# A change to a kernel

A Trainium2 kernel in raw Bass. Each change is traced through the code before it is run; then its result is given, and at the end why.

## The inputs

The reference program's inputs, by name, type and shape:

~~~text
x: float32 [1, 16, 2048, 2048]
L0_conv_qw1: float32 [1, 2048, 1, 2, 16]
L0_conv_qw2: float32 [1, 2048, 1, 2, 16]
L0_conv_kw1: float32 [1, 2048, 1, 2, 16]
L0_conv_kw2: float32 [1, 2048, 1, 2, 16]
L0_conv_qdd: float32 [1, 2048, 1, 16]
L0_conv_kdd: float32 [1, 2048, 1, 16]
L0_conv_w: float32 [1, 16, 16]
L1_conv_qw1: float32 [1, 2048, 1, 2, 16]
L1_conv_qw2: float32 [1, 2048, 1, 2, 16]
L1_conv_kw1: float32 [1, 2048, 1, 2, 16]
L1_conv_kw2: float32 [1, 2048, 1, 2, 16]
L1_conv_qdd: float32 [1, 2048, 1, 16]
L1_conv_kdd: float32 [1, 2048, 1, 16]
L1_conv_w: float32 [1, 16, 16]
L2_conv_w: float32 [1, 16, 16]
L2_conv_qw1: float32 [1, 2048, 1, 2, 16]
L2_conv_qw2: float32 [1, 2048, 1, 2, 16]
L2_conv_kw1: float32 [1, 2048, 1, 2, 16]
L2_conv_kw2: float32 [1, 2048, 1, 2, 16]
L2_conv_qdd: float32 [1, 2048, 1, 16]
L2_conv_kdd: float32 [1, 2048, 1, 16]
L3_conv_qw1: float32 [1, 2048, 1, 2, 16]
L3_conv_qw2: float32 [1, 2048, 1, 2, 16]
L3_conv_kw1: float32 [1, 2048, 1, 2, 16]
L3_conv_kw2: float32 [1, 2048, 1, 2, 16]
L3_conv_qdd: float32 [1, 2048, 1, 16]
L3_conv_kdd: float32 [1, 2048, 1, 16]
L3_conv_w: float32 [1, 16, 16]
~~~

## The kernel

This version passes the check below.

~~~python
from contextlib import ExitStack
import concourse.bass as bass
from concourse import mybir
F32 = mybir.dt.float32
ALU = mybir.AluOpType
ACT = mybir.ActivationFunctionType
P = 128
C = 16
L = 4
RANK = 2
T = S = 2048
G8 = P // C
TC = 256
SC = P
TG = TC // G8
SG = SC // G8
CHUNKS = T // TC
PAIRS = S // SC // 2
FREE = C * TC
BANK = 512
UNITS = FREE // BANK
AG = BANK // P
BG = BANK // TC
MIX_BANKS = 4
BX_BANKS = 2
TR_BANKS = 2
STAGE = 4
DMA = 16
HALF = 16
A_UNITS = L * TG // HALF
RAW = HALF * C * RANK
COEF = HALF * (RANK + 1)
KS = 2 * RANK * C + C
POOL_C = 12
HK_OPS = RANK * (C - 1)
K2_OPS = RANK * C - POOL_C - 1
V_SLOTS = 4
B_STEPS, A_STEPS = 4, 5
class Step:
    def __init__(self, it, k, ch, pr, first=False, last=False, chunk_end=False):
        self.it, self.k, self.ch, self.pr = it, k, ch, pr
        self.first, self.last, self.chunk_end = first, last, chunk_end
        self.has_m, self.has_e = not (last and k == 4), not first
        self.m_slot, self.e_slot = k % 2, (k + 1) % 2
        self.m_layer = 0 if k in (0, 1, 4) else 2
        self.e_layer = 1 if k in (1, 2) else 3
        self.parity = k % 2
        self.tr_extra = UNITS * {0: 0, 1: 0, 2: 1, 3: 3, 4: 5}[k]
    def count(self, per_step, extra=0):
        return self.it * (4 * per_step) + (per_step * self.k + extra)
    def transposed(self, extra=0):
        return self.it * (6 * UNITS) + (self.tr_extra + extra)
    def pairs(self, per_pair, extra=0):
        return self.it * per_pair + extra
def build_program(nc, x_t, x_s, q_second, q_coef, k_second, k_coef, k_scalars, w, shapes, out):
    with ExitStack() as ctx:
        def sb(name, cols):
            return ctx.enter_context(nc.sbuf_tensor(name, [P, cols], F32))
        def sem(name):
            return ctx.enter_context(nc.semaphore(name))
        by_t = [sb(f"by_t{x}", FREE) for x in "ab"]
        by_s = [sb(f"by_s{x}", FREE) for x in "ab"]
        pixels = [sb(f"pixels{x}", FREE) for x in "ab"]
        stage = sb("stage", STAGE * BANK)
        a_table = [sb(f"a_table{l}", TG * P) for l in range(L)]
        b_table = [sb(f"b_table{j}", SG * P) for j in range(2)]
        b_second = [sb(f"b_second{j}", RAW) for j in range(2)]
        b_coef = [sb(f"b_coef{j}", COEF) for j in range(2)]
        a_second = [sb(f"a_second{j}", RAW) for j in range(2)]
        a_coef = [sb(f"a_coef{j}", COEF) for j in range(2)]
        rank_terms = sb("rank_terms", RAW)
        diag_terms = sb("diag_terms", HALF * C)
        compact = sb("compact", HALF * C)
        hk = sb("hk", 2 * RANK * TC)
        v = sb("v", V_SLOTS * TC)
        kscal = [sb(f"kscal{j}", KS) for j in range(2)]
        w_eye = sb("w_eye", L * C)
        consts = sb("consts", P + 2 * G8 + 2 * C)
        ident = consts[:, 0:P]
        same_t = consts[:, P:P + G8]
        same_s = consts[:, P + G8:P + 2 * G8]
        eye_t = consts[:, P + 2 * G8:P + 2 * G8 + C]
        eye_s = consts[:, P + 2 * G8 + C:]
        mix_psum = [ctx.enter_context(nc.psum_tensor(f"mix_psum{i}", [P, BANK], F32)) for i in range(MIX_BANKS)]
        bx_psum = [ctx.enter_context(nc.psum_tensor(f"bx_psum{i}", [P, BANK], F32)) for i in range(BX_BANKS)]
        tr_psum = [ctx.enter_context(nc.psum_tensor(f"tr_psum{i}", [P, BANK], F32)) for i in range(TR_BANKS)]
        consts_in = sem("consts_in")
        by_t_in = [sem(f"by_t_in_{x}") for x in "ab"]
        by_s_in = [sem(f"by_s_in_{x}") for x in "ab"]
        by_s_moved = [sem(f"by_s_moved_{x}") for x in "ab"]
        bx_moved = [sem(f"bx_moved{j}") for j in range(STAGE)]
        stored = [sem(f"stored_{x}") for x in "ab"]
        b_raw_in = [sem(f"b_raw_in{j}") for j in range(2)]
        a_raw_in = [sem(f"a_raw_in{j}") for j in range(2)]
        kscal_in = [sem(f"kscal_in{j}") for j in range(2)]
        transposed = sem("transposed")
        bx_ready = sem("bx_ready")
        mixed = sem("mixed")
        by_t_copied = sem("by_t_copied")
        bx_staged = sem("bx_staged")
        hk_begun = sem("hk_begun")
        scaled = sem("scaled")
        v_ready = sem("v_ready")
        hk_added = sem("hk_added")
        added = sem("added")
        k2_added = sem("k2_added")
        v_added = sem("v_added")
        e_complete = sem("e_complete")
        w_eye_ready = sem("w_eye_ready")
        a_table_step = sem("a_table_step")
        b_table_step = sem("b_table_step")
        b_built = sem("b_built")
        a_built = sem("a_built")
        block = ctx.enter_context(nc.Block())
        def channel(slot, c):
            return pixels[slot][:, c * TC:(c + 1) * TC]
        def pixel_unit(slot, u):
            return pixels[slot][:, :].rearrange("s (q g) -> s q g", g=TG)[:, :, u * AG:(u + 1) * AG]
        def hk_of(step, i):
            j = step.parity * RANK + i
            return hk[:, j * TC:(j + 1) * TC]
        def k1(step, i, c):
            j = i * C + c
            return kscal[step.parity][:, j:j + 1]
        def k2(step, i, c):
            j = (RANK + i) * C + c
            return kscal[step.parity][:, j:j + 1]
        def kdd(step, c):
            return kscal[step.parity][:, 2 * RANK * C + c:2 * RANK * C + c + 1]
        def for_all_steps(eng, body, prologue):
            prologue()
            def pair(ch, pr, chunk_end=False, last=False):
                it = eng.snap(ch * PAIRS + pr) if not (isinstance(ch, int) and isinstance(pr, int)) else ch * PAIRS + pr
                for k in (1, 2, 3, 4):
                    body(Step(it, k, ch, pr, last=last, chunk_end=chunk_end))
            with eng.Fori(0, CHUNKS - 1) as ch:
                with eng.Fori(0, PAIRS - 1) as pr:
                    pair(ch, pr)
                pair(ch, PAIRS - 1, chunk_end=True)
            with eng.Fori(0, PAIRS - 1) as pr:
                pair(CHUNKS - 1, pr)
            pair(CHUNKS - 1, PAIRS - 1, last=True)
        step0 = Step(0, 0, 0, 0, first=True)
        @block.sync
        def _(sp):
            def load_by_t(slot, it):
                nc.sync.dma_start(by_t[slot][:, :], x_t[bass.ds(it * 2 + slot, 1)].rearrange("a p f -> (a p) f")
                                  ).then_inc(by_t_in[slot], DMA)
            def load_by_s(slot, it):
                nc.sync.dma_start(by_s[slot][:, :], x_s[bass.ds(it * 2 + slot, 1)].rearrange("a p f -> (a p) f")
                                  ).then_inc(by_s_in[slot], DMA)
            def load_b_raw(parity, half_layer, slot, pr):
                j = (pr * 2 + slot) * 2 + half_layer
                src = k_second[bass.ds(j, 1)].rearrange("a s f -> (a s) f").unsqueeze(1).to_broadcast([G8, C, RAW])
                nc.sync.dma_start(b_second[parity][:, :], src).then_inc(b_raw_in[parity], DMA)
                nc.sync.dma_start(b_coef[parity][:, :], k_coef[bass.ds(j, 1)].rearrange("a p f -> (a p) f")
                                  ).then_inc(b_raw_in[parity], DMA)
            def load_kscal(parity, half_layer, slot, pr):
                j = (pr * 2 + slot) * 2 + half_layer
                nc.sync.dma_start(kscal[parity][:, :], k_scalars[bass.ds(j, 1)].rearrange("a p f -> (a p) f")
                                  ).then_inc(kscal_in[parity], DMA)
            def move_bx(st):
                m = st.m_slot
                for u in range(UNITS):
                    sp.wait_ge(bx_staged, st.count(UNITS, u + 1))
                    for h in range(BG):
                        g = u * BG + h
                        src = stage[:, (u % STAGE) * BANK + h * TC:(u % STAGE) * BANK + (h + 1) * TC]
                        dst = pixels[m][g * G8:(g + 1) * G8, :].rearrange("s (c t) -> s c t", c=C)
                        nc.sync.dma_start(dst, src).then_inc(bx_moved[u % STAGE], DMA)
            def move_by_s(st):
                e = st.e_slot
                for g in range(SG):
                    src = pixels[e][g * G8:(g + 1) * G8, :].rearrange("s (c t) -> s c t", c=C)
                    nc.sync.dma_start(by_s[e][:, g * TC:(g + 1) * TC], src).then_inc(by_s_moved[e], DMA)
            def body(st):
                k = st.k
                nxt = 0 if st.chunk_end or st.last else st.pr + 1
                raw = {1: (1, 1, st.pr), 2: (0, 0, nxt), 3: (0, 1, nxt), 4: (1, 0, nxt)}[k]
                if k == 1 or (k <= 3 and not st.last):
                    sp.wait_ge(b_built, st.count(1, 1))
                    load_b_raw(st.parity, *raw)
                if not (st.last and k == 4):
                    src = {1: (0, 1, st.pr), 2: (1, 0, st.pr), 3: (1, 1, st.pr), 4: (0, 0, nxt)}[k]
                    sp.wait_ge(hk_added, st.count(HK_OPS, 1 - HK_OPS))
                    load_kscal(1 - st.parity, *src)
                if k == 3 and not st.last:
                    sp.wait_ge(bx_ready, st.count(UNITS))
                    load_by_s(0, st.it + 1)
                if k == 4 and not st.last:
                    sp.wait_ge(bx_ready, st.count(UNITS))
                    load_by_s(1, st.it + 1)
                    sp.wait_ge(stored[0], st.pairs(DMA, DMA))
                    load_by_t(0, st.it + 1)
                if st.has_m:
                    move_bx(st)
                sp.wait_ge(e_complete, st.count(1))
                e = st.e_slot
                if st.e_layer == 1:
                    move_by_s(st)
                else:
                    nc.sync.dma_start(out[bass.ds(st.it * 2 + e, 1)].rearrange("a p f -> (a p) f"),
                                      pixels[e][:, :]).then_inc(stored[e], DMA)
                if k == 4 and not st.last:
                    load_by_t(1, st.it + 1)
                if k == 4:
                    sp.wait_ge(stored[1], st.pairs(DMA, DMA))
                    if st.last:
                        sp.wait_ge(stored[0], st.pairs(DMA, DMA))
                    else:
                        load_b_raw(st.parity, *raw)
            def prologue():
                nc.sync.dma_start(consts[:, :], shapes).then_inc(consts_in, DMA)
                nc.sync.dma_start(w_eye[:, :], w.unsqueeze(1).to_broadcast([C, G8, L * C])).then_inc(consts_in, DMA)
                load_b_raw(0, 0, 0, 0)
                load_b_raw(1, 0, 1, 0)
                load_kscal(1, 0, 0, 0)
                load_by_s(0, 0)
                load_by_t(0, 0)
                load_by_s(1, 0)
                load_by_t(1, 0)
                sp.wait_ge(b_built, 1)
                load_b_raw(0, 1, 0, 0)
                move_bx(step0)
            for_all_steps(sp, body, prologue)
        @block.tensor
        def _(pe):
            def transposes(st, slot, first_unit):
                for u in range(UNITS):
                    pe.wait_ge(by_t_copied, st.transposed(first_unit + u + 1))
                    for g in range(AG):
                        src = pixel_unit(slot, u)[:, :, g]
                        last = nc.tensor.matmul(tr_psum[u % TR_BANKS][:, g * P:(g + 1) * P], src, ident,
                                                is_transpose=True, start=True, stop=True)
                    last.then_inc(transposed, 1)
            def b_products(st):
                m = st.m_slot
                if st.m_layer == 0:
                    pe.wait_ge(by_s_in[m], (st.pairs(DMA, DMA * (2 if st.k == 4 else 1))))
                else:
                    pe.wait_ge(by_s_moved[m], st.pairs(SG * DMA, SG * DMA))
                pe.wait_ge(b_built, st.count(1, 1))
                for u in range(UNITS):
                    if not (st.first and u < BX_BANKS):
                        pe.wait_ge(bx_staged, st.count(UNITS, u + 1 - BX_BANKS))
                    for h in range(BG):
                        g = u * BG + h
                        last = nc.tensor.matmul(bx_psum[u % BX_BANKS][:, h * TC:(h + 1) * TC],
                                                b_table[st.parity][:, g * P:(g + 1) * P],
                                                by_s[m][:, g * TC:(g + 1) * TC], start=True, stop=True)
                    last.then_inc(bx_ready, 1)
            def a_products(st, slot, layer, unit0, tr_units):
                for u in range(UNITS):
                    if tr_units is not None:
                        pe.wait_ge(by_t_copied, st.transposed(tr_units + u + 1 + TR_BANKS))
                    if not (st.first and u < MIX_BANKS):
                        pe.wait_ge(added, st.count(2 * UNITS, unit0 + u + 1 - MIX_BANKS))
                    for g in range(AG):
                        j = u * AG + g
                        last = nc.tensor.matmul(mix_psum[u % MIX_BANKS][:, g * P:(g + 1) * P],
                                                by_t[slot][:, j * P:(j + 1) * P],
                                                a_table[layer][:, j * P:(j + 1) * P], start=True, stop=True)
                    last.then_inc(mixed, 1)
            def wait_a_table(st, layer, next_chunk=False):
                pe.wait_ge(a_built, st.ch * A_UNITS + (A_UNITS * next_chunk + 2 * (layer + 1)))
            def body(st):
                pe.wait_ge(added, st.count(2 * UNITS, -UNITS))
                transposes(st, st.e_slot, 0)
                if st.m_layer == 2:
                    pe.wait_ge(e_complete, st.count(1, -1))
                    transposes(st, st.m_slot, UNITS)
                if st.has_m:
                    b_products(st)
                wait_a_table(st, st.e_layer)
                a_products(st, st.e_slot, st.e_layer, -UNITS, 0)
                if st.has_m:
                    wait_a_table(st, st.m_layer, next_chunk=st.chunk_end and st.k == 4)
                    if st.m_layer == 0:
                        pe.wait_ge(by_t_in[st.m_slot], st.pairs(DMA, DMA * (2 if st.k == 4 else 1)))
                    a_products(st, st.m_slot, st.m_layer, 0, UNITS if st.m_layer == 2 else None)
            def prologue():
                pe.wait_ge(consts_in, 2 * DMA)
                b_products(step0)
                wait_a_table(step0, 0)
                pe.wait_ge(by_t_in[0], DMA)
                a_products(step0, 0, 0, 0, None)
            for_all_steps(pe, body, prologue)
        @block.scalar
        def _(act):
            def copy_transposes(st, slot, first_unit, after=None):
                for u in range(UNITS):
                    act.wait_ge(transposed, st.transposed(first_unit + u + 1))
                    nc.scalar.activation(by_t[slot][:, u * BANK:(u + 1) * BANK], tr_psum[u % TR_BANKS][:, :],
                                         ACT.Copy).then_inc(by_t_copied, 1)
                    if after:
                        after(u)
            def stage_bx(st, after=None):
                for u in range(UNITS):
                    act.wait_ge(bx_ready, st.count(UNITS, u + 1))
                    if not (st.first and u < STAGE):
                        act.wait_ge(bx_moved[u % STAGE], st.count(2 * BG * DMA, (u // STAGE) * BG * DMA))
                    nc.scalar.activation(stage[:, (u % STAGE) * BANK:(u % STAGE + 1) * BANK], bx_psum[u % BX_BANKS][:, :],
                                         ACT.Copy).then_inc(bx_staged, 1)
                    if after:
                        after(u)
            def scale_by_kdd(st, c):
                if c:
                    act.wait_ge(hk_added, st.count(HK_OPS, RANK * c - HK_OPS))
                ch = channel(st.e_slot, c)
                nc.scalar.activation(ch, ch, ACT.Copy, scale=kdd(st, c)).then_inc(scaled, 1)
            def body(st):
                act.wait_ge(kscal_in[st.parity], st.pairs(2 * DMA, DMA * {1: 1, 2: 1, 3: 2, 4: 2}[st.k]))
                act.wait_ge(added, st.count(2 * UNITS, -UNITS))
                for i in range(RANK):
                    nc.scalar.activation(hk_of(st, i), channel(st.e_slot, 0), ACT.Copy,
                                         scale=k1(st, i, 0)).then_inc(hk_begun, 1)
                copy_transposes(st, st.e_slot, 0)
                pending = list(range(C))
                def some(n):
                    def run(u):
                        for _ in range(n):
                            if pending:
                                scale_by_kdd(st, pending.pop(0))
                    return run
                if st.m_layer == 2:
                    copy_transposes(st, st.m_slot, UNITS, some(1))
                if st.has_m:
                    stage_bx(st, some(1 if st.m_layer == 2 else 2))
                some(C)(0)
                for c in range(POOL_C):
                    if c == 0:
                        act.wait_ge(hk_added, st.count(HK_OPS))
                    act.wait_ge(v_added, st.count(POOL_C, c + 1 - POOL_C))
                    j = c % V_SLOTS
                    nc.scalar.activation(v[:, j * TC:(j + 1) * TC], hk_of(st, 1), ACT.Copy,
                                         scale=k2(st, 1, c)).then_inc(v_ready, 1)
            def prologue():
                act.sem_inc(by_t_copied, TR_BANKS)
                stage_bx(step0)
            for_all_steps(act, body, prologue)
        @block.vector
        def _(dve):
            def add_mixed(st, slot, unit0, u):
                dve.wait_ge(mixed, st.count(2 * UNITS, unit0 + u + 1))
                dst = pixel_unit(slot, u)
                src = mix_psum[u % MIX_BANKS][:, :].rearrange("s (g q) -> s q g", g=AG)
                nc.vector.tensor_tensor(dst, src, dst, ALU.add).then_inc(added, 1)
            def bx_in_pixels(st):
                for j in range(STAGE):
                    dve.wait_ge(bx_moved[j], st.count(2 * BG * DMA, 2 * BG * DMA))
            def body(st):
                e = st.e_slot
                dve.wait_ge(kscal_in[st.parity], st.pairs(2 * DMA, DMA * {1: 1, 2: 1, 3: 2, 4: 2}[st.k]))
                dve.wait_ge(added, st.count(2 * UNITS, -UNITS))
                for c in range(1, C):
                    for i in range(RANK):
                        j = RANK * (c - 1) + i
                        if c == 1:
                            dve.wait_ge(hk_begun, st.count(RANK, i + 1 - RANK))
                        else:
                            dve.wait_ge(hk_added, st.count(HK_OPS, j - 1 - HK_OPS))
                        nc.vector.scalar_tensor_tensor(out=hk_of(st, i), in0=channel(e, c), scalar=k1(st, i, c),
                                                       in1=hk_of(st, i), op0=ALU.mult, op1=ALU.add
                                                       ).then_inc(hk_added, 1)
                dve.wait_ge(scaled, st.count(C))
                for u in range(UNITS):
                    add_mixed(st, e, -UNITS, u)
                terms = [(c, 0) for c in range(C)] + [(c, 1) for c in range(POOL_C, C)]
                units = list(range(UNITS)) if st.has_m else []
                dve.wait_ge(hk_added, st.count(HK_OPS))
                dve.wait_ge(added, st.count(2 * UNITS))
                for n, (c, i) in enumerate(terms[:-1]):
                    if i == 1:
                        dve.wait_ge(k2_added, st.count(K2_OPS, c + 1 - K2_OPS))
                    nc.vector.scalar_tensor_tensor(out=channel(e, c), in0=hk_of(st, i), scalar=k2(st, i, c),
                                                   in1=channel(e, c), op0=ALU.mult, op1=ALU.add
                                                   ).then_inc(k2_added, 1)
                    if n % 2 and n >= 3 and units:
                        if units[0] == 0:
                            bx_in_pixels(st)
                        add_mixed(st, st.m_slot, 0, units.pop(0))
                for u in units:
                    add_mixed(st, st.m_slot, 0, u)
                dve.wait_ge(k2_added, st.count(K2_OPS))
                dve.wait_ge(v_added, st.count(POOL_C, V_SLOTS))
                c, i = terms[-1]
                nc.vector.scalar_tensor_tensor(out=channel(e, c), in0=hk_of(st, i), scalar=k2(st, i, c),
                                               in1=channel(e, c), op0=ALU.mult, op1=ALU.add).then_inc(e_complete, 1)
            def prologue():
                bx_in_pixels(step0)
                for u in range(UNITS):
                    add_mixed(step0, 0, 0, u)
            for_all_steps(dve, body, prologue)
        @block.gpsimd
        def _(pool):
            def build_compact(second, coef, eye, w, step, before):
                grid = compact[:, :].rearrange("p (g c) -> p g c", c=C)
                diag = diag_terms[:, :].rearrange("p (g c) -> p g c", c=C)
                terms = rank_terms[:, :].rearrange("p (g i c) -> p g i c", i=RANK, c=C)
                nc.gpsimd.tensor_tensor(
                    rank_terms[:, :].rearrange("p (g c) -> p g c", c=C),
                    second[:, :].rearrange("p (g c) -> p g c", c=C),
                    coef[:, 0:HALF * RANK].unsqueeze(2).to_broadcast([P, HALF * RANK, C]), ALU.mult).then_inc(step, 1)
                pool.wait_ge(step, before + 1)
                nc.gpsimd.tensor_tensor(grid, terms[:, :, 0, :], terms[:, :, 1, :], ALU.add).then_inc(step, 1)
                nc.gpsimd.tensor_tensor(
                    diag, eye.unsqueeze(1).to_broadcast([P, HALF, C]),
                    coef[:, HALF * RANK:].unsqueeze(2).to_broadcast([P, HALF, C]), ALU.mult).then_inc(step, 1)
                pool.wait_ge(step, before + 3)
                nc.gpsimd.tensor_tensor(grid, grid, diag, ALU.add).then_inc(step, 1)
                pool.wait_ge(step, before + 4)
                if w is not None:
                    nc.gpsimd.tensor_tensor(grid, grid, w.unsqueeze(1).to_broadcast([P, HALF, C]),
                                            ALU.add).then_inc(step, 1)
                    pool.wait_ge(step, before + 5)
                return grid
            def build_b_table(parity, before):
                grid = build_compact(b_second[parity], b_coef[parity], eye_s, None, b_table_step, before)
                nc.gpsimd.tensor_tensor(
                    b_table[parity][:, :].rearrange("p (g s c) -> p g s c", s=G8, c=C),
                    grid.unsqueeze(2).to_broadcast([P, HALF, G8, C]),
                    same_s.unsqueeze(1).unsqueeze(3).to_broadcast([P, HALF, G8, C]), ALU.mult).then_inc(b_built, 1)
            def build_a_half(layer, half, before):
                build_compact(a_second[half], a_coef[half], eye_t, w_eye[:, layer * C:(layer + 1) * C],
                              a_table_step, before)
                nc.gpsimd.tensor_tensor(
                    a_table[layer][:, half * HALF * P:(half + 1) * HALF * P].rearrange("p (g t) -> p g t", t=G8),
                    compact[:, :].unsqueeze(2).to_broadcast([P, HALF * C, G8]),
                    same_t.unsqueeze(1).to_broadcast([P, HALF * C, G8]), ALU.mult).then_inc(a_built, 1)
            def build_b(st):
                par = 1 - st.parity
                loads = {0: 1, 1: 2, 2: 2, 3: 3, 4: 3}[st.k]
                pool.wait_ge(b_raw_in[par], st.pairs(2 * 2 * DMA, loads * 2 * DMA))
                pool.wait_ge(b_built, st.count(1, 1))
                halves = {1: 0, 2: 0, 3: 2, 4: 4}[st.k] if st.chunk_end else 0
                if st.first:
                    pool.wait_ge(a_built, 2)
                else:
                    pool.wait_ge(a_built, st.ch * A_UNITS + (A_UNITS + halves))
                    pool.wait_ge(bx_ready, st.count(UNITS))
                build_b_table(par, st.count(B_STEPS, B_STEPS))
            def load_a_raw(ch, layer, half):
                j = (ch * L + layer) * 2 + half
                src = q_second[bass.ds(j, 1)].to_broadcast([C, G8, RAW])
                nc.gpsimd.dma_start(a_second[half][:, :], src).then_inc(a_raw_in[half], DMA)
                nc.gpsimd.dma_start(a_coef[half][:, :], q_coef[bass.ds(j, 1)].rearrange("a p f -> (a p) f")
                                    ).then_inc(a_raw_in[half], DMA)
            def build_a(ch, layer, b_tables, free=None):
                for half in range(2):
                    if not (isinstance(ch, int) and ch == 0 and layer == 0):
                        pool.wait_ge(a_built, ch * A_UNITS + (2 * layer + half - 1))
                    load_a_raw(ch, layer, half)
                pool.wait_ge(b_built, b_tables)
                if free is not None:
                    pool.wait_ge(*free)
                for half in range(2):
                    pool.wait_ge(a_raw_in[half], ch * (L * 2 * DMA) + (layer + 1) * 2 * DMA)
                    if half or layer or not (isinstance(ch, int) and ch == 0):
                        pool.wait_ge(a_built, ch * A_UNITS + (2 * layer + half))
                    build_a_half(layer, half, ch * (A_UNITS * A_STEPS) + (2 * layer + half) * A_STEPS)
            def add_v(st):
                for c in range(POOL_C):
                    pool.wait_ge(v_ready, st.count(POOL_C, c + 1 - POOL_C))
                    pool.wait_ge(k2_added, st.count(K2_OPS, c + 1 - K2_OPS))
                    ch = channel(st.e_slot, c)
                    j = c % V_SLOTS
                    term = nc.gpsimd.tensor_tensor(ch, ch, v[:, j * TC:(j + 1) * TC], ALU.add)
                    term.then_inc(v_added, 1)
            def body(st):
                if not (st.last and st.k >= 3):
                    build_b(st)
                add_v(st)
                if st.chunk_end and st.k >= 2:
                    layer = st.k - 2
                    build_a(st.ch + 1, layer, st.count(1, 2), (mixed, st.count(2 * UNITS, -UNITS)))
                    if layer == 2:
                        build_a(st.ch + 1, 3, st.count(1, 2), (mixed, st.count(2 * UNITS)))
            def prologue():
                pool.sem_inc(v_added, V_SLOTS)
                pool.wait_ge(consts_in, 2 * DMA)
                w_rows = w_eye[:, :].rearrange("p (l c) -> p l c", c=C)
                nc.gpsimd.tensor_tensor(w_rows, w_rows, eye_t.unsqueeze(1).to_broadcast([P, L, C]),
                                        ALU.add).then_inc(w_eye_ready, 1)
                pool.wait_ge(b_raw_in[0], 2 * DMA)
                build_b_table(0, 0)
                pool.wait_ge(w_eye_ready, 1)
                build_a(0, 0, 1)
                build_b(step0)
                for layer in (1, 2, 3):
                    build_a(0, layer, 2)
            for_all_steps(pool, body, prologue)
MATMUL_LAYERS, ELEMENT_LAYERS = (0, 2), (1, 3)
def kernel(**inputs):
    import numpy as np
    import concourse.bacc as bacc
    from concourse.bass_utils import run_bass_kernel_spmd
    def per_layer(name):
        return [np.asarray(inputs[f"L{l}_conv_{name}"]) for l in range(L)]
    stiles, halves = S // SC, TG // HALF
    x = np.asarray(inputs["x"]).reshape(C, T, S)
    x_t = x.reshape(C, CHUNKS, G8, TG, stiles, SC).transpose(1, 4, 0, 2, 3, 5).reshape(-1, P, FREE)
    x_s = x.reshape(C, CHUNKS, TC, stiles, SG, G8).transpose(1, 3, 5, 0, 4, 2).reshape(-1, P, FREE)
    q1 = np.stack([a.reshape(CHUNKS, G8, halves, HALF, RANK, C) for a in per_layer("qw1")], 1)
    q2 = np.stack([a.reshape(CHUNKS, G8, halves, HALF, RANK, C) for a in per_layer("qw2")], 1)
    qd = np.stack([a.reshape(CHUNKS, G8, halves, HALF, C) for a in per_layer("qdd")], 1)
    q_second = q2.transpose(0, 1, 3, 2, 4, 5, 6).reshape(-1, G8, RAW)
    q_coef = np.concatenate([q1.transpose(0, 1, 3, 6, 2, 4, 5).reshape(-1, P, HALF * RANK),
                             qd.transpose(0, 1, 3, 5, 2, 4).reshape(-1, P, HALF)], 2)
    k1, k2, kd = per_layer("kw1"), per_layer("kw2"), per_layer("kdd")
    m1 = np.stack([k1[l].reshape(stiles, SG, G8, RANK, C) for l in MATMUL_LAYERS], 1)
    m2 = np.stack([k2[l].reshape(stiles, SG, G8, RANK, C) for l in MATMUL_LAYERS], 1)
    md = np.stack([kd[l].reshape(stiles, SG, G8, C) for l in MATMUL_LAYERS], 1)
    k_second = m2.transpose(0, 1, 3, 2, 4, 5).reshape(-1, G8, RAW)
    k_coef = np.concatenate([m1.transpose(0, 1, 3, 5, 2, 4).reshape(-1, P, SG * RANK),
                             md.transpose(0, 1, 3, 4, 2).reshape(-1, P, SG)], 2)
    k_scalars = np.stack([np.concatenate([k1[l].reshape(stiles, SC, RANK * C), k2[l].reshape(stiles, SC, RANK * C),
                                          kd[l].reshape(stiles, SC, C)], 2) for l in ELEMENT_LAYERS], 1)
    k_scalars = k_scalars.reshape(-1, P, KS)
    w = np.stack([a.reshape(C, C) for a in per_layer("w")], 1).reshape(C, L * C)
    p = np.arange(P)[:, None]
    shapes = np.concatenate([p == np.arange(P), p % G8 == np.arange(G8), p // C == np.arange(G8),
                             p // G8 == np.arange(C), p % C == np.arange(C)], 1).astype(np.float32)
    nc = bacc.Bacc("TRN2", target_bir_lowering=False, num_devices=1)
    arrays, args = {}, []
    for name, a in (("x_t", x_t), ("x_s", x_s), ("q_second", q_second), ("q_coef", q_coef), ("k_second", k_second),
                    ("k_coef", k_coef), ("k_scalars", k_scalars), ("w", w), ("shapes", shapes)):
        arrays[name] = np.ascontiguousarray(a)
        args.append(nc.dram_tensor(name, a.shape, F32, kind="ExternalInput").ap())
    args.append(nc.dram_tensor("out", (CHUNKS * stiles, P, FREE), F32, kind="ExternalOutput").ap())
    build_program(nc, *args)
    result = run_bass_kernel_spmd(nc, [arrays], core_ids=[0]).results[0]["out"]
    return result.reshape(CHUNKS, stiles, SC, C, TC).transpose(3, 0, 4, 1, 2).reshape(1, C, T, S)
~~~

## The check

Each version is built for the chip and then run in the instruction-level simulator with its race detector on. The run must end, and the outputs must be finite and agree with the reference within bounds. A version can fail by a data race, a semaphore race, a deadlock, NaN or inf, wrong values, a read of memory that it has not written, or a refusal by the build. The simulator fills memory that was never written with NaN and refuses most reads of bytes that still belong to an earlier tile.

## Change 1, to the kernel above

~~~diff
--- before.py
+++ after.py
@@ -24,6 +24,7 @@
 MIX_BANKS = 4
 BX_BANKS = 2
 TR_BANKS = 2
+TR_LAG = 3
 STAGE = 4
 DMA = 16
 HALF = 16
@@ -32,8 +33,9 @@
 COEF = HALF * (RANK + 1)
 KS = 2 * RANK * C + C
 POOL_C = 12
-HK_OPS = RANK * (C - 1)
+HK_OPS = RANK * C
 K2_OPS = RANK * C - POOL_C - 1
+EARLY, FM0, FM2, EVERY, SC0, SC2, SCB, SCB2, BM0, BM2, BFIRST, AHEAD = 1, 6, 8, 3, 6, 3, 2, 2, 8, 5, 0, 2
 V_SLOTS = 4
 B_STEPS, A_STEPS = 4, 5
 class Step:
@@ -45,7 +47,8 @@
         self.m_layer = 0 if k in (0, 1, 4) else 2
         self.e_layer = 1 if k in (1, 2) else 3
         self.parity = k % 2
-        self.tr_extra = UNITS * {0: 0, 1: 0, 2: 1, 3: 3, 4: 5}[k]
+        self.tr_extra = UNITS * {0: 0, 1: 1, 2: 2, 3: 4, 4: 6}[k]
+        self.tr_new = UNITS if self.m_layer == 2 else 0
     def count(self, per_step, extra=0):
         return self.it * (4 * per_step) + (per_step * self.k + extra)
     def transposed(self, extra=0):
@@ -87,7 +90,7 @@
         consts_in = sem("consts_in")
         by_t_in = [sem(f"by_t_in_{x}") for x in "ab"]
         by_s_in = [sem(f"by_s_in_{x}") for x in "ab"]
-        by_s_moved = [sem(f"by_s_moved_{x}") for x in "ab"]
+        by_s_moved = [[sem(f"by_s_moved_{x}{u}") for u in range(UNITS)] for x in "ab"]
         bx_moved = [sem(f"bx_moved{j}") for j in range(STAGE)]
         stored = [sem(f"stored_{x}") for x in "ab"]
         b_raw_in = [sem(f"b_raw_in{j}") for j in range(2)]
@@ -98,7 +101,6 @@
         mixed = sem("mixed")
         by_t_copied = sem("by_t_copied")
         bx_staged = sem("bx_staged")
-        hk_begun = sem("hk_begun")
         scaled = sem("scaled")
         v_ready = sem("v_ready")
         hk_added = sem("hk_added")
@@ -172,37 +174,38 @@
                 e = st.e_slot
                 for g in range(SG):
                     src = pixels[e][g * G8:(g + 1) * G8, :].rearrange("s (c t) -> s c t", c=C)
-                    nc.sync.dma_start(by_s[e][:, g * TC:(g + 1) * TC], src).then_inc(by_s_moved[e], DMA)
+                    nc.sync.dma_start(by_s[e][:, g * TC:(g + 1) * TC], src).then_inc(by_s_moved[e][g // BG], DMA)
             def body(st):
                 k = st.k
                 nxt = 0 if st.chunk_end or st.last else st.pr + 1
                 raw = {1: (1, 1, st.pr), 2: (0, 0, nxt), 3: (0, 1, nxt), 4: (1, 0, nxt)}[k]
-                if k == 1 or (k <= 3 and not st.last):
+                if k == 1:
                     sp.wait_ge(b_built, st.count(1, 1))
                     load_b_raw(st.parity, *raw)
-                if not (st.last and k == 4):
-                    src = {1: (0, 1, st.pr), 2: (1, 0, st.pr), 3: (1, 1, st.pr), 4: (0, 0, nxt)}[k]
+                elif k <= 3:
+                    sp.wait_ge(transposed, st.transposed(UNITS))
+                    load_b_raw(st.parity, *raw)
+                src = {1: (0, 1, st.pr), 2: (1, 0, st.pr), 3: (1, 1, st.pr), 4: (0, 0, nxt)}[k]
+                if k < 4:
                     sp.wait_ge(hk_added, st.count(HK_OPS, 1 - HK_OPS))
                     load_kscal(1 - st.parity, *src)
-                if k == 3 and not st.last:
-                    sp.wait_ge(bx_ready, st.count(UNITS))
-                    load_by_s(0, st.it + 1)
-                if k == 4 and not st.last:
-                    sp.wait_ge(bx_ready, st.count(UNITS))
-                    load_by_s(1, st.it + 1)
+                elif not st.last:
                     sp.wait_ge(stored[0], st.pairs(DMA, DMA))
-                    load_by_t(0, st.it + 1)
+                    load_kscal(1 - st.parity, *src)
                 if st.has_m:
                     move_bx(st)
+                if k >= 3 and not st.last:
+                    e = st.e_slot
+                    sp.wait_ge(bx_ready, st.count(UNITS))
+                    load_by_s(e, st.it + 1)
+                    sp.wait_ge(mixed, st.count(2 * UNITS))
+                    load_by_t(e, st.it + 1)
                 sp.wait_ge(e_complete, st.count(1))
-                e = st.e_slot
                 if st.e_layer == 1:
                     move_by_s(st)
                 else:
-                    nc.sync.dma_start(out[bass.ds(st.it * 2 + e, 1)].rearrange("a p f -> (a p) f"),
-                                      pixels[e][:, :]).then_inc(stored[e], DMA)
-                if k == 4 and not st.last:
-                    load_by_t(1, st.it + 1)
+                    nc.sync.dma_start(out[bass.ds(st.it * 2 + st.e_slot, 1)].rearrange("a p f -> (a p) f"),
+                                      pixels[st.e_slot][:, :]).then_inc(stored[st.e_slot], DMA)
                 if k == 4:
                     sp.wait_ge(stored[1], st.pairs(DMA, DMA))
                     if st.last:
@@ -225,22 +228,23 @@
             for_all_steps(sp, body, prologue)
         @block.tensor
         def _(pe):
-            def transposes(st, slot, first_unit):
-                for u in range(UNITS):
-                    pe.wait_ge(by_t_copied, st.transposed(first_unit + u + 1))
-                    for g in range(AG):
-                        src = pixel_unit(slot, u)[:, :, g]
-                        last = nc.tensor.matmul(tr_psum[u % TR_BANKS][:, g * P:(g + 1) * P], src, ident,
-                                                is_transpose=True, start=True, stop=True)
-                    last.then_inc(transposed, 1)
-            def b_products(st):
-                m = st.m_slot
-                if st.m_layer == 0:
+            def transpose_unit(st, slot, first_unit, u):
+                pe.wait_ge(by_t_copied, st.transposed(first_unit + u + 1))
+                for g in range(AG):
+                    src = pixel_unit(slot, u)[:, :, g]
+                    last = nc.tensor.matmul(tr_psum[u % TR_BANKS][:, g * P:(g + 1) * P], src, ident,
+                                            is_transpose=True, start=True, stop=True)
+                last.then_inc(transposed, 1)
+            def b_products(st, before=None, between=None):
+                m, m_layer_2 = st.m_slot, st.m_layer == 2
+                if not m_layer_2:
                     pe.wait_ge(by_s_in[m], (st.pairs(DMA, DMA * (2 if st.k == 4 else 1))))
-                else:
-                    pe.wait_ge(by_s_moved[m], st.pairs(SG * DMA, SG * DMA))
                 pe.wait_ge(b_built, st.count(1, 1))
                 for u in range(UNITS):
+                    if before:
+                        before(u)
+                    if m_layer_2:
+                        pe.wait_ge(by_s_moved[m][u], st.pairs(BG * DMA, BG * DMA))
                     if not (st.first and u < BX_BANKS):
                         pe.wait_ge(bx_staged, st.count(UNITS, u + 1 - BX_BANKS))
                     for h in range(BG):
@@ -249,94 +253,114 @@
                                                 b_table[st.parity][:, g * P:(g + 1) * P],
                                                 by_s[m][:, g * TC:(g + 1) * TC], start=True, stop=True)
                     last.then_inc(bx_ready, 1)
-            def a_products(st, slot, layer, unit0, tr_units):
-                for u in range(UNITS):
-                    if tr_units is not None:
-                        pe.wait_ge(by_t_copied, st.transposed(tr_units + u + 1 + TR_BANKS))
-                    if not (st.first and u < MIX_BANKS):
-                        pe.wait_ge(added, st.count(2 * UNITS, unit0 + u + 1 - MIX_BANKS))
-                    for g in range(AG):
-                        j = u * AG + g
-                        last = nc.tensor.matmul(mix_psum[u % MIX_BANKS][:, g * P:(g + 1) * P],
-                                                by_t[slot][:, j * P:(j + 1) * P],
-                                                a_table[layer][:, j * P:(j + 1) * P], start=True, stop=True)
-                    last.then_inc(mixed, 1)
+                    if between:
+                        between(u)
+            def a_product_unit(st, slot, layer, unit0, tr_unit, u):
+                if tr_unit is not None:
+                    pe.wait_ge(by_t_copied, st.transposed(tr_unit + u + 1 + TR_BANKS))
+                if not (st.first and u < MIX_BANKS):
+                    pe.wait_ge(added, st.count(2 * UNITS, unit0 + u + 1 - MIX_BANKS))
+                for g in range(AG):
+                    j = u * AG + g
+                    last = nc.tensor.matmul(mix_psum[u % MIX_BANKS][:, g * P:(g + 1) * P],
+                                            by_t[slot][:, j * P:(j + 1) * P],
+                                            a_table[layer][:, j * P:(j + 1) * P], start=True, stop=True)
+                last.then_inc(mixed, 1)
             def wait_a_table(st, layer, next_chunk=False):
                 pe.wait_ge(a_built, st.ch * A_UNITS + (A_UNITS * next_chunk + 2 * (layer + 1)))
+            def m_products(st, tr_unit):
+                for u in range(UNITS + TR_LAG):
+                    if u < UNITS:
+                        a_product_unit(st, st.m_slot, st.m_layer, 0, tr_unit, u)
+                    if u >= TR_LAG:
+                        pe.wait_ge(added, st.count(2 * UNITS, u - TR_LAG + 1))
+                        transpose_unit(st, st.m_slot, st.tr_new, u - TR_LAG)
             def body(st):
-                pe.wait_ge(added, st.count(2 * UNITS, -UNITS))
-                transposes(st, st.e_slot, 0)
+                def e_products(units):
+                    for u in units:
+                        a_product_unit(st, st.e_slot, st.e_layer, -UNITS, -UNITS, u)
+                wait_a_table(st, st.e_layer)
+                e_products(range(MIX_BANKS))
+                rest = list(range(MIX_BANKS, UNITS))
+                def some_e_products(count):
+                    e_products([rest.pop(0) for _ in range(min(count, len(rest)))])
                 if st.m_layer == 2:
                     pe.wait_ge(e_complete, st.count(1, -1))
-                    transposes(st, st.m_slot, UNITS)
+                    for u in range(AHEAD):
+                        transpose_unit(st, st.m_slot, 0, u)
+                def transposes(u):
+                    if u + AHEAD < UNITS:
+                        transpose_unit(st, st.m_slot, 0, u + AHEAD)
                 if st.has_m:
-                    b_products(st)
-                wait_a_table(st, st.e_layer)
-                a_products(st, st.e_slot, st.e_layer, -UNITS, 0)
+                    b_products(st, transposes if st.m_layer == 2 else None,
+                               lambda u: some_e_products(1 if u >= (BM2 if st.m_layer == 2 else BM0) else 0))
+                some_e_products(UNITS)
                 if st.has_m:
                     wait_a_table(st, st.m_layer, next_chunk=st.chunk_end and st.k == 4)
                     if st.m_layer == 0:
                         pe.wait_ge(by_t_in[st.m_slot], st.pairs(DMA, DMA * (2 if st.k == 4 else 1)))
-                    a_products(st, st.m_slot, st.m_layer, 0, UNITS if st.m_layer == 2 else None)
+                    m_products(st, 0 if st.m_layer == 2 else None)
             def prologue():
                 pe.wait_ge(consts_in, 2 * DMA)
                 b_products(step0)
                 wait_a_table(step0, 0)
                 pe.wait_ge(by_t_in[0], DMA)
-                a_products(step0, 0, 0, 0, None)
+                m_products(step0, None)
             for_all_steps(pe, body, prologue)
         @block.scalar
         def _(act):
-            def copy_transposes(st, slot, first_unit, after=None):
-                for u in range(UNITS):
-                    act.wait_ge(transposed, st.transposed(first_unit + u + 1))
-                    nc.scalar.activation(by_t[slot][:, u * BANK:(u + 1) * BANK], tr_psum[u % TR_BANKS][:, :],
-                                         ACT.Copy).then_inc(by_t_copied, 1)
-                    if after:
-                        after(u)
-            def stage_bx(st, after=None):
-                for u in range(UNITS):
-                    act.wait_ge(bx_ready, st.count(UNITS, u + 1))
-                    if not (st.first and u < STAGE):
-                        act.wait_ge(bx_moved[u % STAGE], st.count(2 * BG * DMA, (u // STAGE) * BG * DMA))
-                    nc.scalar.activation(stage[:, (u % STAGE) * BANK:(u % STAGE + 1) * BANK], bx_psum[u % BX_BANKS][:, :],
-                                         ACT.Copy).then_inc(bx_staged, 1)
-                    if after:
-                        after(u)
+            def copy_transpose(st, slot, first_unit, u):
+                act.wait_ge(transposed, st.transposed(first_unit + u + 1))
+                nc.scalar.activation(by_t[slot][:, u * BANK:(u + 1) * BANK], tr_psum[u % TR_BANKS][:, :],
+                                     ACT.Copy).then_inc(by_t_copied, 1)
+            def stage_bx(st, u):
+                act.wait_ge(bx_ready, st.count(UNITS, u + 1))
+                if not (st.first and u < STAGE):
+                    act.wait_ge(bx_moved[u % STAGE], st.count(2 * BG * DMA, (u // STAGE) * BG * DMA))
+                nc.scalar.activation(stage[:, (u % STAGE) * BANK:(u % STAGE + 1) * BANK], bx_psum[u % BX_BANKS][:, :],
+                                     ACT.Copy).then_inc(bx_staged, 1)
             def scale_by_kdd(st, c):
-                if c:
-                    act.wait_ge(hk_added, st.count(HK_OPS, RANK * c - HK_OPS))
+                act.wait_ge(hk_added, st.count(HK_OPS, RANK * (c + 1) - HK_OPS))
                 ch = channel(st.e_slot, c)
                 nc.scalar.activation(ch, ch, ACT.Copy, scale=kdd(st, c)).then_inc(scaled, 1)
             def body(st):
                 act.wait_ge(kscal_in[st.parity], st.pairs(2 * DMA, DMA * {1: 1, 2: 1, 3: 2, 4: 2}[st.k]))
-                act.wait_ge(added, st.count(2 * UNITS, -UNITS))
-                for i in range(RANK):
-                    nc.scalar.activation(hk_of(st, i), channel(st.e_slot, 0), ACT.Copy,
-                                         scale=k1(st, i, 0)).then_inc(hk_begun, 1)
-                copy_transposes(st, st.e_slot, 0)
-                pending = list(range(C))
-                def some(n):
-                    def run(u):
-                        for _ in range(n):
-                            if pending:
-                                scale_by_kdd(st, pending.pop(0))
-                    return run
+                channels = list(range(C))
+                def scale_some(count):
+                    for _ in range(min(count, len(channels))):
+                        scale_by_kdd(st, channels.pop(0))
+                scale_some(SC2 if st.m_layer == 2 else SC0)
                 if st.m_layer == 2:
-                    copy_transposes(st, st.m_slot, UNITS, some(1))
+                    for u in range(AHEAD):
+                        copy_transpose(st, st.m_slot, 0, u)
+                        scale_some(1)
                 if st.has_m:
-                    stage_bx(st, some(1 if st.m_layer == 2 else 2))
-                some(C)(0)
-                for c in range(POOL_C):
-                    if c == 0:
-                        act.wait_ge(hk_added, st.count(HK_OPS))
-                    act.wait_ge(v_added, st.count(POOL_C, c + 1 - POOL_C))
-                    j = c % V_SLOTS
-                    nc.scalar.activation(v[:, j * TC:(j + 1) * TC], hk_of(st, 1), ACT.Copy,
-                                         scale=k2(st, 1, c)).then_inc(v_ready, 1)
+                    for u in range(UNITS):
+                        if st.m_layer == 2 and u + AHEAD < UNITS:
+                            copy_transpose(st, st.m_slot, 0, u + AHEAD)
+                        stage_bx(st, u)
+                        scale_some(SCB if st.m_layer == 0 else SCB2)
+                scale_some(C)
+                products = list(range(POOL_C))
+                def multiply_some(count):
+                    for _ in range(min(count, len(products))):
+                        c = products.pop(0)
+                        if c == 0:
+                            act.wait_ge(hk_added, st.count(HK_OPS))
+                        act.wait_ge(v_added, st.count(POOL_C, c + 1 - POOL_C))
+                        j = c % V_SLOTS
+                        nc.scalar.activation(v[:, j * TC:(j + 1) * TC], hk_of(st, 1), ACT.Copy,
+                                             scale=k2(st, 1, c)).then_inc(v_ready, 1)
+                multiply_some(POOL_C)
+                if st.has_m:
+                    for u in range(UNITS):
+                        copy_transpose(st, st.m_slot, st.tr_new, u)
             def prologue():
                 act.sem_inc(by_t_copied, TR_BANKS)
-                stage_bx(step0)
+                for u in range(UNITS):
+                    stage_bx(step0, u)
+                for u in range(UNITS):
+                    copy_transpose(step0, 0, 0, u)
             for_all_steps(act, body, prologue)
         @block.vector
         def _(dve):
@@ -352,40 +376,42 @@
                 e = st.e_slot
                 dve.wait_ge(kscal_in[st.parity], st.pairs(2 * DMA, DMA * {1: 1, 2: 1, 3: 2, 4: 2}[st.k]))
                 dve.wait_ge(added, st.count(2 * UNITS, -UNITS))
+                for i in range(RANK):
+                    nc.vector.tensor_scalar(out=hk_of(st, i), in0=channel(e, 0), scalar1=k1(st, i, 0), scalar2=None,
+                                            op0=ALU.mult).then_inc(hk_added, 1)
                 for c in range(1, C):
                     for i in range(RANK):
-                        j = RANK * (c - 1) + i
-                        if c == 1:
-                            dve.wait_ge(hk_begun, st.count(RANK, i + 1 - RANK))
-                        else:
-                            dve.wait_ge(hk_added, st.count(HK_OPS, j - 1 - HK_OPS))
+                        dve.wait_ge(hk_added, st.count(HK_OPS, RANK * (c - 1) + i + 1 - HK_OPS))
                         nc.vector.scalar_tensor_tensor(out=hk_of(st, i), in0=channel(e, c), scalar=k1(st, i, c),
                                                        in1=hk_of(st, i), op0=ALU.mult, op1=ALU.add
                                                        ).then_inc(hk_added, 1)
                 dve.wait_ge(scaled, st.count(C))
                 for u in range(UNITS):
                     add_mixed(st, e, -UNITS, u)
-                terms = [(c, 0) for c in range(C)] + [(c, 1) for c in range(POOL_C, C)]
-                units = list(range(UNITS)) if st.has_m else []
                 dve.wait_ge(hk_added, st.count(HK_OPS))
                 dve.wait_ge(added, st.count(2 * UNITS))
-                for n, (c, i) in enumerate(terms[:-1]):
-                    if i == 1:
-                        dve.wait_ge(k2_added, st.count(K2_OPS, c + 1 - K2_OPS))
-                    nc.vector.scalar_tensor_tensor(out=channel(e, c), in0=hk_of(st, i), scalar=k2(st, i, c),
-                                                   in1=channel(e, c), op0=ALU.mult, op1=ALU.add
-                                                   ).then_inc(k2_added, 1)
-                    if n % 2 and n >= 3 and units:
-                        if units[0] == 0:
-                            bx_in_pixels(st)
+                def add_term(c, i):
+                    return nc.vector.scalar_tensor_tensor(out=channel(e, c), in0=hk_of(st, i), scalar=k2(st, i, c),
+                                                          in1=channel(e, c), op0=ALU.mult, op1=ALU.add)
+                units = list(range(UNITS)) if st.has_m else []
+                def add_mixed_some(count):
+                    if units and len(units) == UNITS:
+                        bx_in_pixels(st)
+                    for _ in range(min(count, len(units))):
                         add_mixed(st, st.m_slot, 0, units.pop(0))
-                for u in units:
-                    add_mixed(st, st.m_slot, 0, u)
+                for c in range(C):
+                    add_term(c, 0).then_inc(k2_added, 1)
+                    first = FM2 if st.m_layer == 2 else FM0
+                    if c >= first and (c - first) % EVERY == 0:
+                        add_mixed_some(1)
+                for c in range(POOL_C, C - 1):
+                    dve.wait_ge(k2_added, st.count(K2_OPS, c + 1 - K2_OPS))
+                    add_term(c, 1).then_inc(k2_added, 1)
+                    add_mixed_some(EARLY)
                 dve.wait_ge(k2_added, st.count(K2_OPS))
                 dve.wait_ge(v_added, st.count(POOL_C, V_SLOTS))
-                c, i = terms[-1]
-                nc.vector.scalar_tensor_tensor(out=channel(e, c), in0=hk_of(st, i), scalar=k2(st, i, c),
-                                               in1=channel(e, c), op0=ALU.mult, op1=ALU.add).then_inc(e_complete, 1)
+                add_term(C - 1, 1).then_inc(e_complete, 1)
+                add_mixed_some(UNITS)
             def prologue():
                 bx_in_pixels(step0)
                 for u in range(UNITS):
@@ -467,9 +493,11 @@
                     term = nc.gpsimd.tensor_tensor(ch, ch, v[:, j * TC:(j + 1) * TC], ALU.add)
                     term.then_inc(v_added, 1)
             def body(st):
-                if not (st.last and st.k >= 3):
+                if not (st.last and st.k >= 3) and BFIRST:
                     build_b(st)
                 add_v(st)
+                if not (st.last and st.k >= 3) and not BFIRST:
+                    build_b(st)
                 if st.chunk_end and st.k >= 2:
                     layer = st.k - 2
                     build_a(st.ch + 1, layer, st.count(1, 2), (mixed, st.count(2 * UNITS, -UNITS)))
~~~

### Trace

1. Hunks in order.
 - Constants: `TR_LAG = 3`, `HK_OPS` 30 to 32, and a tuple giving EARLY=1, FM0=6, FM2=8, EVERY=3, SC0=6, SC2=3, SCB=SCB2=2, BM0=8, BM2=5, BFIRST=0, AHEAD=2.
 - Step: `tr_extra` in units 0,1,2,4,6, and `tr_new`.
 - Semaphores: `by_s_moved` becomes 2x8, `hk_begun` goes.
 - Sync: b_raw, kscal, by_s and by_t loads wait differently; `move_by_s` increments per unit.
 - PE: e-slot transposes move into the previous step's `m_products`; m-slot transposes interleave with `b_products`.
 - ACT: the hk start is gone; scaling and copies are reordered.
 - DVE: `tensor_scalar` starts hk; the m adds are respread and `e_complete` comes earlier.
 - Pool: `add_v` runs before `build_b`.

2. Transpose counts. UNITS is 8. Step 0 makes 8, step 1 makes 8, steps 2 and 3 make 16 each, step 4 makes 8. The bases are 0, 8, 16, 32, 48. The end of step 4 is 56, and the next k=1 base is 48+8=56. The e products wait for `st.transposed(-UNITS + u + 1 + TR_BANKS)`, which is the previous step's new unit u plus the two initial increments. The counts agree.

3. Bank reuse in `tr_psum`. At step 2 the first new transpose waits for `by_t_copied` at base+8+1. Less the initial 2, copies 0..6 are done, and unit 6 was the last user of bank 0. Ordered.

4. Does a copy overwrite `by_t` before its product reads it? In `m_products`, unit v is transposed after `added >= count(16, v+1)`. That add waited for `mixed` of product v, the reader of the same 512 columns. For m transposes at step 2, the readers were step 1's e products, earlier on PE. The Trainium skill says matmuls start and complete in program order. Closed.

5. Does PE transpose pixels that others change? Unit v uses columns with g in 4v..4v+3; later adds touch other g. In the next step ACT scales the same slot in place, but its previous step ended with `copy_transpose(st, st.m_slot, st.tr_new, u)` for all eight units, so every transpose read is finished. DVE adds e units only after `scaled` reaches 16.

6. Is `move_bx` safe at step 2? Unit 0 writes partitions 0..15 over all columns of `pixels[0]`, while PE has issued only m transposes 0,1,2 before b unit 0. Units 3..7 still need those partitions. For k=2,3 sync first executes `sp.wait_ge(transposed, st.transposed(UNITS))`, which covers all eight m transposes and sits before `move_bx`. At k=1 and k=4, m_layer is 0 and the slot was stored first; `stored[0]` is awaited before `move_bx` at k=4, and `stored[1]` at the end of k=4.

7. Do `move_by_s` reads finish before `move_bx` writes? PE no longer waits for all sixteen. It waits for `by_s_moved[m][u]` at 32 per pair. Those two DMAs read partitions of g=2u and 2u+1, exactly the groups that `move_bx` unit u writes after bx_ready and bx_staged. Each unit has its own semaphore, so partial DMA increments cannot mix. Closed.

8. Does the wait in step 6 form a cycle? ACT stages 0..3 without this step's moves; stage 4 needs `bx_moved[0]`. PE issues transpose 7 before b unit 5. That needs copy 5, which ACT makes in its u=3 trip before stage 3. B unit 4 needs three staged units. So transposed reaches 8 without stage 4, sync proceeds, and stage 4 follows.

9. Interleaved e products for layer 2: after b unit 5, e unit 4 waits for the first e add, which needs `scaled` 16. ACT has scaled 3+2, then 2 per trip: 7, 9, 11, 13, 15, and 16 after stage 5. Stage 5 needs bx_ready 6, already issued by PE, and the move of unit 1. DVE then adds, and PE continues. For layer 0, BM0=8 leaves e units 4..7 until after all b units. No cycle.

10. M adds and multiplies. Product 6 follows transpose 2, which needs new copy 0, behind ACT's twelve multiplies. With FM0=6, DVE adds units at c=6,9,12,15, then three more up to unit 6 before `e_complete`. The multiplies need k2_added only up to 8 through Pool, reached after c=7, when at most unit 0 was required. With FM2=8 fewer are required. Product 3 precedes transpose 0, so DVE's early adds are available. `e_complete` waits for all twelve Pool adds, which do not need PE's later products. Closed.

11. hk. Two `tensor_scalar` ops give counts 1 and 2; the STT at (c,i) waits for `RANK*(c-1)+i+1`, the previous write of the same hk. Its operands are SBUF tensors and a [P,1] scalar, legal on VectorE. ACT channel c waits for `RANK*(c+1)`, so both reads of channel c are over. k2: 16+3=19=K2_OPS, then the last term.

12. kscal reload. For k<4 the first hk op of step k has waited for all m adds of step k-1, which DVE issued after `e_complete`, which waited for every Pool add and hence every ACT multiply; `scaled` covers kdd. DVE is a strict FIFO; does the late STT finish its read? Eight-slot issue order alone is not completion proof, but sync itself waited for step k-1's `e_complete`, so the semaphore proves it. At k=1 it waited in the preceding k=4. At k=4 the same wait stands in step 3. Counts 16,16,32,32 match the loads.

13. b_raw reload at k=2,3. Transposes from unit 2 onward come after PE's `b_built` wait inside `b_products`, so transposed(8) implies the old raw data were consumed. The last pair now makes two unused loads with nxt=0; indices are in range, Pool builds nothing from them, and for the k=2 load step 3's table reads the other parity. No reader is disturbed.

14. by_s/by_t loads at k=3: by_s[0] was last read in step 2. by_t[0] is last read by step 3's e products, covered by `mixed >= count(16)`, while ACT copies in step 3 go to by_t[1]. k=4 mirrors this on slot 1. Sync's wait for mixed needs nothing that sync issues later.

15. Pool order: `add_v` needs nothing from the next table. `build_b` still waits for bx_ready of this step, so the other b_table is free. At a chunk end, halves 0,2,4 match layers built at k=2,3. `free` waits 24, 40, 56 at those steps cover the last uses, and layer 3 waits for mixed 64.

16. Forecast. No fault was found. The riskiest access is `move_bx` writing pixels that PE still transposes in steps 2 and 3; `sp.wait_ge(transposed, st.transposed(UNITS))` closes it, and step 8 shows that the wait can be met. The remaining doubt is how a detector treats the interleaved columns of step 5, which are disjoint by element. The version should pass.

Verdict before the run: it passes the check (chance of passing: 88 in 100).

### Result

The version failed with a semaphore race.

~~~text
SemaphoreRace: The program ends on core 0 but no engine of the core is ordered after these semaphore increments. Wait for each on core 0 before the program ends (a plain Pool drain also waits for Pool's own DMAs):
  semaphore $127 b_raw_in0: SP (I-1176) (incremented it to 4112), SP (I-1177) (incremented it to 4128)
  semaphore $128 b_raw_in1: SP (I-1222) (incremented it to 4112), SP (I-1223) (incremented it to 4128)
~~~

## Trying a fix

The message names two DMA increments each on b_raw_in0 and b_raw_in1, to 4112 and 4128, that nothing is ordered after. For parity 0 the prologue gives 64 and 63 pairs give 64 each, so 4096; for parity 1 it is 32, 63 times 64, and 32 at the last k=1. Pool's final waits ask for no more than 4096. The new `elif k <= 3:` dropped `not st.last`, so the last pair's k=2 and k=3 each add two loads that no table build awaits. Step 13 noticed them and called them harmless. A repair must drop only those loads. The wait on `transposed` must stay for the last pair, because it also keeps `move_bx` behind PE's transposes; guarding the whole branch would remove it. The k=4 loads are already guarded.

~~~diff
--- before.py
+++ after.py
@@ -185,5 +185,6 @@
                 elif k <= 3:
                     sp.wait_ge(transposed, st.transposed(UNITS))
-                    load_b_raw(st.parity, *raw)
+                    if not st.last:
+                        load_b_raw(st.parity, *raw)
                 src = {1: (0, 1, st.pr), 2: (1, 0, st.pr), 3: (1, 1, st.pr), 4: (0, 0, nxt)}[k]
                 if k < 4:
~~~

Both semaphores now end at 4096. Pool waits for that on b_raw_in0 in the last pair's k=1 build and on b_raw_in1 in its k=2 build, so every increment is awaited. The wait on `transposed` still precedes `move_bx` in every pair, and other counts are untouched. The remaining risk is a second fault that the message at the program's end hid; the other loads of the last pair all have readers, so a pass is expected. Chance of passing: 94 in 100.

The patched version passed the check.

The run confirms that the two semaphores' unawaited increments are gone; no chip ran the patched version. It cures the fault by issuing fewer loads, adds no order, and gives up nothing that the change uses. "A repair must drop only those loads" is too strong: the message itself asks for a wait on each, so a wait on both final totals before the end would also do.

## Why change 1 failed

The rule is the message's own: before the program ends, some engine must be ordered after each DMA increment. Before the change `if k == 1 or (k <= 3 and not st.last):` kept each raw load of steps 1 to 3 paired with a table build, whose wait supplied that order; the final sync waits cover only `stored`. No output depends on the extra loads. Whether late writes or increments could harm what follows on a chip was not run.

The trace in hindsight. Step 13 went wrong. It closed on "Pool builds nothing from them" and "No reader is disturbed", so it treated a missing reader as safety, considering the data bytes but not the `.then_inc(b_raw_in[parity], DMA)` on each load. With no `build_b` to consume them there was no wait.

Comparing the last total, 4128, with Pool's last threshold, 4096, would have shown two unobserved increments of 16 per semaphore. The surviving guard for `load_kscal` at k=4 pointed to the same place. Step 1 recorded the sync hunk as loads that "wait differently" and missed that the set of loads grew. Step 16 then found no fault.

The counts in steps 2, 8 and 9 hold when redone. Two smaller statements were false without changing a conclusion. Step 12 said that DVE issued all m adds after `e_complete`, but only the last one or two come after it, which is enough because the wait on `added` covers them all. Step 15 said that `build_b` waits for bx_ready of this step, but with the prologue's eight units counted, `st.count(UNITS)` is the end of the previous step's b products, whose table is the one being rebuilt.

To carry over. When a change drops a last-iteration guard from a semaphore-incrementing DMA, compare the semaphore's final total with the largest value any engine waits for before the program ends; under this checker some engine must still be ordered after the increment of a load without a consumer, for example by a wait or, by the message, a plain Pool drain if Pool issued it.
